# Reordering the start of the third graph-attention layer across the Vector, Scalar and Tensor engines, with an early Exp table load

A Trainium2 kernel in raw Bass, reviewed for correctness before it was run.

## The reference

~~~python
import numpy as np
import jax
import jax.numpy as jnp
def _softmax(x, axis=-1):
    return jax.nn.softmax(x, axis=axis)
def _gelu(x):
    return jax.nn.gelu(x, approximate=True)
def _silu(x):
    return jax.nn.silu(x)
def _sigmoid(x):
    return jax.nn.sigmoid(x)
def _layernorm(x, axis=-1, eps=1e-05):
    m = jnp.mean(x, axis=axis, keepdims=True)
    v = jnp.var(x, axis=axis, keepdims=True)
    return (x - m) / jnp.sqrt(v + eps)
def _scatter_add(tgt, idx, src, axis=0):
    return tgt.at[idx].add(src)
def _segment_sum(src, seg, n):
    return jax.ops.segment_sum(src, seg, n)
kernel_name = 'mk_gnn_resnorm_d2_gnn_r32_a4d7d7'
def setup_inputs(seed: int=0):
    np.random.seed(seed)
    _w = jnp.asarray
    def _rec_inputs():
        import jax
        import jax.numpy as jnp
        _gk = jax.random.key(seed)
        x = -0.0003713 + 1 * jax.random.normal(jax.random.fold_in(_gk, 1), (3125, 256), jnp.float32)
        _s = jax.random.randint(jax.random.fold_in(_gk, 2), (25000,), 0, 3125, jnp.int32)
        _d = jax.random.randint(jax.random.fold_in(_gk, 3), (25000,), 0, 3125, jnp.int32)
        _loop = jnp.arange(3125, dtype=jnp.int32)
        src = jnp.concatenate([_s, _d, _loop])
        dst = jnp.concatenate([_d, _s, _loop])
        _o = jnp.argsort(dst, stable=True)
        src = src[_o]
        dst = dst[_o]
        edge_attr_3 = -1.09012e-05 + 0.99985 * jax.random.normal(jax.random.fold_in(_gk, 11), (53125, 3), jnp.float32)
        return (x, src, dst, edge_attr_3)
    x, src, dst, edge_attr_3 = _rec_inputs()
    def _L0_gnn_setup():
        import jax, jax.numpy as jnp
        import numpy as np
        N = 50000
        E = 25000
        F_DIM = 256
        H = 4
        C = 64
        SLOPE = 0.2
        def gat_layer(x, src, dst, W, a_src, a_dst, bias, heads, out_ch):
            n = x.shape[0]
            xW = (x @ W).reshape(n, heads, out_ch)
            alpha_s = jnp.sum(xW * a_src, axis=-1)
            alpha_d = jnp.sum(xW * a_dst, axis=-1)
            e = jax.nn.leaky_relu(alpha_s[src] + alpha_d[dst], SLOPE)
            m = jax.ops.segment_max(e, dst, num_segments=n)
            w = jnp.exp(e - m[dst])
            z = jax.ops.segment_sum(w, dst, num_segments=n)
            alpha = w / z[dst]
            out = jax.ops.segment_sum(xW[src] * alpha[:, :, None], dst, num_segments=n)
            return out.reshape(n, heads * out_ch) + bias
        key = jax.random.key(seed)
        ks = jax.random.split(key, 11)
        s = 0.05
        return {'x': jax.random.normal(ks[0], (N, F_DIM), jnp.float32), 'edge_index': jax.random.randint(ks[1], (2, E), 0, N), 'W1': jax.random.normal(ks[2], (F_DIM, H * C), jnp.float32) * s, 'a_src1': jax.random.normal(ks[3], (H, C), jnp.float32) * s, 'a_dst1': jax.random.normal(ks[4], (H, C), jnp.float32) * s, 'b1': jnp.zeros((H * C,), jnp.float32), 'W2': jax.random.normal(ks[5], (H * C, F_DIM), jnp.float32) * s, 'a_src2': jax.random.normal(ks[6], (1, F_DIM), jnp.float32) * s, 'a_dst2': jax.random.normal(ks[7], (1, F_DIM), jnp.float32) * s, 'b2': jnp.zeros((F_DIM,), jnp.float32)}
    _L0_gnn_all = _L0_gnn_setup()
    _L0_gnn_in = {k: v for k, v in _L0_gnn_all.items() if k in ('W1', 'a_src1', 'a_dst1', 'b1', 'W2', 'a_src2', 'a_dst2', 'b2')}
    del _L0_gnn_all
    def _L1_gnn_setup():
        import jax, jax.numpy as jnp
        import numpy as np
        N = 50000
        E = 12500
        IN = 256
        H = 8
        D = 32
        EF = 3
        key = jax.random.key(seed)
        ks = jax.random.split(key, 8)
        x = jax.random.normal(ks[0], (N, IN), dtype=jnp.float32)
        edge_index = jax.random.randint(ks[1], (2, E), 0, N, dtype=jnp.int64)
        edge_attr = jax.random.normal(ks[2], (E, EF), dtype=jnp.float32)
        W = jax.random.normal(ks[3], (H * D, IN), dtype=jnp.float32) * np.float32(np.sqrt(2.0 / (IN + H * D)))
        a_src = jax.random.normal(ks[4], (H, D), dtype=jnp.float32) * np.float32(np.sqrt(2.0 / (H + D)))
        a_dst = jax.random.normal(ks[5], (H, D), dtype=jnp.float32) * np.float32(np.sqrt(2.0 / (H + D)))
        edge_W = jax.random.normal(ks[6], (H * D, EF), dtype=jnp.float32) * np.float32(np.sqrt(2.0 / (EF + H * D)))
        edge_b = jnp.zeros((H * D,), dtype=jnp.float32)
        bias = jnp.zeros((H * D,), dtype=jnp.float32)
        return {'x': x, 'W': W, 'a_src': a_src, 'a_dst': a_dst, 'edge_W': edge_W, 'edge_b': edge_b, 'bias': bias, 'edge_attr': edge_attr, 'edge_index': edge_index}
    _L1_gnn_all = _L1_gnn_setup()
    _L1_gnn_in = {k: v for k, v in _L1_gnn_all.items() if k in ('W', 'a_src', 'a_dst', 'edge_W', 'edge_b', 'bias')}
    del _L1_gnn_all
    return {'x': x, 'src': src, 'dst': dst, 'edge_attr_3': edge_attr_3, 'L0_gnn_W1': _L0_gnn_in['W1'], 'L0_gnn_a_src1': _L0_gnn_in['a_src1'], 'L0_gnn_a_dst1': _L0_gnn_in['a_dst1'], 'L0_gnn_b1': _L0_gnn_in['b1'], 'L0_gnn_W2': _L0_gnn_in['W2'], 'L0_gnn_a_src2': _L0_gnn_in['a_src2'], 'L0_gnn_a_dst2': _L0_gnn_in['a_dst2'], 'L0_gnn_b2': _L0_gnn_in['b2'], 'L1_gnn_W': _L1_gnn_in['W'], 'L1_gnn_a_src': _L1_gnn_in['a_src'], 'L1_gnn_a_dst': _L1_gnn_in['a_dst'], 'L1_gnn_edge_W': _L1_gnn_in['edge_W'], 'L1_gnn_edge_b': _L1_gnn_in['edge_b'], 'L1_gnn_bias': _L1_gnn_in['bias']}
def reference(x, src, dst, edge_attr_3, L0_gnn_W1, L0_gnn_a_src1, L0_gnn_a_dst1, L0_gnn_b1, L0_gnn_W2, L0_gnn_a_src2, L0_gnn_a_dst2, L0_gnn_b2, L1_gnn_W, L1_gnn_a_src, L1_gnn_a_dst, L1_gnn_edge_W, L1_gnn_edge_b, L1_gnn_bias):
    import jax
    import jax.numpy as jnp
    def _L0_gnn_ref(x, edge_index, W1, a_src1, a_dst1, b1, W2, a_src2, a_dst2, b2):
        import jax, jax.numpy as jnp
        import numpy as np
        N = 50000
        E = 25000
        F_DIM = 256
        H = 4
        C = 64
        SLOPE = 0.2
        def gat_layer(x, src, dst, W, a_src, a_dst, bias, heads, out_ch):
            n = x.shape[0]
            xW = (x @ W).reshape(n, heads, out_ch)
            alpha_s = jnp.sum(xW * a_src, axis=-1)
            alpha_d = jnp.sum(xW * a_dst, axis=-1)
            e = jax.nn.leaky_relu(alpha_s[src] + alpha_d[dst], SLOPE)
            m = jax.ops.segment_max(e, dst, num_segments=n)
            w = jnp.exp(e - m[dst])
            z = jax.ops.segment_sum(w, dst, num_segments=n)
            alpha = w / z[dst]
            out = jax.ops.segment_sum(xW[src] * alpha[:, :, None], dst, num_segments=n)
            return out.reshape(n, heads * out_ch) + bias
        loop = jnp.arange(N)
        src = jnp.concatenate([edge_index[0], loop])
        dst = jnp.concatenate([edge_index[1], loop])
        h = jax.nn.elu(gat_layer(x, src, dst, W1, a_src1, a_dst1, b1, H, C))
        return gat_layer(h, src, dst, W2, a_src2, a_dst2, b2, 1, F_DIM)
    def _L1_gnn_ref(x, W, a_src, a_dst, edge_W, edge_b, bias, edge_attr, edge_index):
        import jax, jax.numpy as jnp
        import numpy as np
        N = 50000
        E = 12500
        IN = 256
        H = 8
        D = 32
        EF = 3
        n = x.shape[0]
        h = (x @ W.T).reshape(n, H, D)
        src, dst = (edge_index[0], edge_index[1])
        h_src = h[src]
        h_dst = h[dst]
        alpha = jnp.einsum('ehd,hd->eh', h_src, a_src) + jnp.einsum('ehd,hd->eh', h_dst, a_dst)
        enc = jax.nn.relu(edge_attr @ edge_W.T + edge_b).reshape(-1, H, D)
        alpha = alpha + jnp.sum(enc * h_dst, axis=-1)
        alpha = jnp.where(alpha >= 0, alpha, 0.2 * alpha)
        amax = jax.ops.segment_max(alpha, dst, num_segments=n)
        ex = jnp.exp(alpha - amax[dst])
        denom = jax.ops.segment_sum(ex, dst, num_segments=n)
        attn = ex / jnp.maximum(denom[dst], 1e-10)
        out = jax.ops.segment_sum(h_src * attn[..., None], dst, num_segments=n)
        return out.reshape(n, H * D) + bias
    edge_index = jnp.stack([src, dst])
    x = _layernorm(x + _L0_gnn_ref(x, edge_index, L0_gnn_W1, L0_gnn_a_src1, L0_gnn_a_dst1, L0_gnn_b1, L0_gnn_W2, L0_gnn_a_src2, L0_gnn_a_dst2, L0_gnn_b2), axis=-1)
    x = _layernorm(x + _L1_gnn_ref(x, L1_gnn_W, L1_gnn_a_src, L1_gnn_a_dst, L1_gnn_edge_W, L1_gnn_edge_b, L1_gnn_bias, edge_attr_3, edge_index), axis=-1)
    return x
_drawn_inputs = setup_inputs
def setup_inputs(seed=0):
    import zlib
    import numpy as np
    out = dict(_drawn_inputs(seed))
    spreads = {'L0_gnn_b1': (0.0, 0.1),
     'L0_gnn_b2': (0.0, 0.1),
     'L1_gnn_edge_b': (0.0, 0.1),
     'L1_gnn_bias': (0.0, 0.1)}
    factors = {'L0_gnn_a_src1': 2.816, 'L0_gnn_a_dst1': 8.0, 'L0_gnn_a_src2': 8.0, 'L0_gnn_a_dst2': 31.93}
    for name, (base, spread) in spreads.items():
        noise = np.random.default_rng([zlib.crc32(name.encode()), seed]).standard_normal(out[name].shape)
        drawn = base * np.exp(spread * noise) if base else spread * noise
        out[name] = jnp.asarray(drawn.astype(out[name].dtype))
    for name, factor in factors.items():
        out[name] = (out[name] * factor).astype(out[name].dtype)
    return out
~~~

## The kernel before

This version passed the check below.

Parts that the change does not touch are left out, as marked.

~~~python
from contextlib import ExitStack
import concourse.bass as bass
from concourse import mybir
F32 = mybir.dt.float32
I32 = mybir.dt.int32
BF16 = mybir.dt.bfloat16
ALU = mybir.AluOpType
ACT = mybir.ActivationFunctionType
AX = mybir.AxisListType
P = 128
N = 3125
D = 256
E = 53125
BLOCKS = -(-N // P)
FULL = N // P
REST = N - FULL * P
TILES = -(-E // P)
SLOTS = TILES + BLOCKS - 1
B = 11
K = SLOTS // B
BPAD = 12
Q = SLOTS // 4
BIG = 1.0e30
FAR = 200000.0
RING = 3
ROWS = (4, 4, 3)
SHIFT = (0, 1, 0)
EPS = 1e-5
SLOPE = 0.2
SEED = 4
GATHERS = ((0, 4), (4, 8), (8, B))
FACES = ((0, 2), (2, 4), (4, 6), (6, 8), (8, 10), (10, B))
G = len(FACES)
assert SLOTS == B * K and SLOTS == 4 * Q and Q <= P
HEADS = (4, 1, 8)
CH = tuple(D // h for h in HEADS)
COLS = (CH[0] + 2, CH[1] + 2, CH[2] + 1)
VALS = tuple(h * c for h, c in zip(HEADS, COLS))
ROW = tuple(v + h for v, h in zip(VALS, HEADS))
VMAX, RMAX = max(VALS), max(ROW)
SELF = (True, True, False)
META = tuple(h + 3 for h in HEADS)
EARLY = (1, 1, 4)
HOTS = ((0, 6), (6, B))
TURNS = tuple((g, j, min(j + 2, hi)) for g, (lo, hi) in enumerate(HOTS) for j in range(lo, hi, 2))
OWNER = ("AVAAVAAVAAV", "VAAAAAAAAAA", "VAVAVAPAPAP")
OWN = tuple({e: tuple(s for s in range(B) if o[s] == e) for e in "VAP"} for o in OWNER)
LEAD = (3, 2, 2)
TROW = 8
XPART = 4
PAIRS = (BLOCKS + 1) // 2
READY = (range(0, 8), range(8, 14), range(14, 20), range(20, BLOCKS))
NR = len(READY)
BIASED = 11
LATE = B // 2
FIRST = 3
SOON = 17
CLEARED = ((0, 6), (6, B), (B, 18), (18, BLOCKS))
AHEAD = 11
PEN_F, PEN_B, PEN_L, PEN_R, START = range(5)
AT = (
    dict(links=1, finish=4, mask=5, scores=7, tops=10, hot=3, load=5,
         link=2, exp=5, weights=7, hotT=(4, 6), copy=9,
         endsT=0, cols=2, weightsT=6, hotP=range(0, 6), adst=5, scoresT=8),
    dict(links=1, finish=4, mask=5, scores=7, tops=10, hot=3, load=8,
         link=2, exp=5, weights=7, hotT=(4, 6), copy=8,
         endsT=0, cols=2, weightsT=6, hotP=range(0, 6), adst=5, scoresT=8),
    dict(links=2, finish=5, mask=10, scores=5, tops=10, hot=7, load=7,
         link=3, exp=6, weights=8, hotT=(3, 8), copy=9,
         endsT=1, cols=4, weightsT=7, hotP=(0, 1, 2, 5, 6, 7), adst=3, scoresT=8),
)
def faces(k):
# ... lines 73 to 76 left out
class Batch:
    def __init__(self, j, u):
        self.j, self.u = (j + u // RING), u % RING
        self.k = self.j * RING + self.u
    def after(self, n):
        return Batch(self.j, self.u + n)
def gat_kernel(nc, x, src, dst, edge_attr, w1, as1, ad1, b1, w2, as2, ad2, b2, w3, as3, ad3, edge_w, edge_b, b3, out):
    ctx = ExitStack()
    with ctx:
        def sb(name, shape, dt=F32):
            return ctx.enter_context(nc.sbuf_tensor(name, shape, dt))
        def dram(name, shape, dt=F32):
            return nc.dram_tensor(name, shape, dt, kind="Internal").ap()
        def sem(name):
            return ctx.enter_context(nc.semaphore(name))
        dst_pad = dram("dst_pad", (TILES * P,), I32)
        src_pad = dram("src_pad", (TILES * P,), I32)
        attr_pad = dram("attr_pad", (TILES * P * 3,))
        flags_d = dram("flags_d", (SLOTS, 5 * P))
        chain_d = dram("chain_d", (2, SLOTS))
        carry_d = dram("carry_d", (SLOTS, 2, P))
        attrT_d = dram("attrT_d", (9, SLOTS * P), BF16)
        loc_d = dram("loc_d", (SLOTS * P,), BF16)
        table = [dram(f"table{l}", (BLOCKS * P, ROW[l])) for l in range(3)]
        nodes = sb("nodes", [P, BLOCKS, D])
        sums = sb("sums", [P, BLOCKS * VMAX])
        late = sb("late", [P, (BLOCKS * 3 * D + RING * B * P) // 2])
        rows = sb("rows", [P, RING, B, RMAX])
        onehot = sb("onehot", [P, RING, B, P])
        onehotT = sb("onehotT", [P, RING, B * P], BF16)
        locb = sb("locb", [P, RING, B * P], BF16)
        flags = sb("flags", [8 * B, RING, 5, P])
        chain = sb("chain", [1, RING, 8 * (2 * B + 1)])
        carry = sb("carry", [P, RING, P])
        index_all = sb("index_all", [P, SLOTS], I32)
        blk = sb("blk", [1, K * BPAD], I32)
        ntab = sb("ntab", [P, BLOCKS, 16])
        dtab = sb("dtab", [P, BLOCKS, 8])
        dtab3 = sb("dtab3", [P, BLOCKS, 3, 8], BF16)
        score = sb("score", [P, 2, 8 * B])
        adsum = sb("adsum", [P, 8 * B])
        scoreT = sb("scoreT", [8 * B, 2, P])
        top = sb("top", [8 * B, 3, P])
        seg = sb("seg", [8 * B, P])
        expT = sb("expT", [8 * B, 2, P])
        runs = sb("runs", [P, 2, 8 * (B + 1)])
        linkrow = sb("linkrow", [P, 2, 8 * B])
        rise = sb("rise", [1, 8])
        drop = sb("drop", [1, 8])
        scale = sb("scale", [P, 8])
        wgt = sb("wgt", [P, RING, 8 * B])
        prod = sb("prod", [P, 2, 2 * D])
        dots = sb("dots", [P, RING, 8, B])
        wts = [sb(f"wts{l}", [P, 2, D + 2 * HEADS[l]]) for l in range(3)]
        bias = sb("bias", [P, 3, D])
        edgew3 = sb("edgew3", [P, D], BF16)
        ident = sb("ident", [P, P])
        identb = sb("identb", [P, P], BF16)
        pidx = sb("pidx", [P, 1])
        ones = sb("ones", [P, 1])
        eps = sb("eps", [P, 1])
        qzr = sb("qzr", [P, 3 * BLOCKS * 4])
        flat = rows[:, :, :, :].rearrange("p r s c -> p (r s c)")
        at = [B * RMAX]
        def tile(*shape):
            n = 1
            for d in shape:
                n *= d
            at[0] += n
            t = flat[:, at[0] - n:at[0]]
            if len(shape) == 1:
                return t
            return t.rearrange("p (u c) -> p u c", u=shape[0]) if len(shape) == 2 else t.rearrange(
                "p (u c n) -> p u c n", u=shape[0], c=shape[1])
        qz = qzr[:, :].rearrange("p (i b h) -> p i b h", i=3, b=BLOCKS)
        zr = qzr[:, 0:BLOCKS * 8].rearrange("p (b h) -> p b h", b=BLOCKS)
        yin, yT, trow = tile(3, D), tile(3, 2, P), tile(TROW, RMAX)
        work3, expo = tile(3, D), tile(3, D)
        edgew = prod[0:4, 0, 0:D]
        edgew_p = prod[0:4, 1, 0:3 * D // 2].bitcast(BF16).rearrange("p (i f) -> p i f", i=3)
        stats = sb("stats", [P, 2, 6])
        shift = sb("shift", [P, BLOCKS])
        meanvar = sb("meanvar", [P, BLOCKS, 2])
        rstd = sb("rstd", [P, BLOCKS])
        lateb = late[:, :].bitcast(BF16)
        hnode3 = lateb[:, 0:BLOCKS * 3 * D].rearrange("p (b i f) -> p b i f", b=BLOCKS, i=3)
        attrT = lateb[:, BLOCKS * 3 * D:].rearrange("p (r f) -> p r f", r=RING)
        hdiff = prod[:, :, :].rearrange("p r c -> p (r c)").rearrange("p (r c) -> p r c", c=D)
        def diff_of(b):
            return hdiff[:, b % 3, :] if b < B else sums[:, b * VALS[2]:b * VALS[2] + D]
        selfs = [late[:, BLOCKS * 3 * D // 2 - BLOCKS * w:BLOCKS * 3 * D // 2].rearrange("p (b c) -> p b c", b=BLOCKS)
                 for w in (VALS[0], D + 1)]
        rows3 = late[:, 0:B * RMAX].rearrange("p (s c) -> p s c", s=B)
        def part(at, n, p=Q):
            return late[0:p, at:at + n]
        flg = part(0, 4 * 5 * P).rearrange("p (c t e) -> p c t e", c=4, t=5)
        attr_g = part(2560, 1536).rearrange("p (c e j) -> p c e j", c=4, j=3)
        attr_p = part(4096, 1536 * 3 // 2).bitcast(BF16).rearrange("p (i c j e) -> p i c j e", i=3, c=4, j=3)
        loc_b = part(6400, 256).bitcast(BF16)
        car = part(10752, 512).rearrange("p (c e) -> p c e", c=4)
        iota = part(11264, P, P)
        dst_g = part(6656, 512).bitcast(I32)
# ... lines 179 to 207 left out
        bank = [ctx.enter_context(nc.psum_tensor(f"bank{i}", [P, 512], F32)) for i in range(8)]
        ps_hot, ps_T, ps_e = bank[0], bank[1], bank[2]
        ps_hotb = [[bank[i][:, :].bitcast(BF16) for i in two] for two in ((0, 7), (0, 7), (0, 0))]
        AD, WT, QT, FAC = 0, 264, 352, 440
        ps_left, ps_right = ps_T[0:1, 256:256 + 8 * (B + 1)], ps_T[0:1, 352:352 + 8 * B]
        ps_col = ps_T[0:8 * B, 440:442]
        LINES = 8 * B
        ps_leftw = ps_T[:, 256:256 + 8 * (B + 1)].rearrange("p (h s) -> p h s", h=8)
        ps_rightw = ps_T[:, 352:352 + LINES]
        LAST, NEXT, FIRST_T = 0, 1, 2
# ... lines 218 to 223 left out
        names = (
            "hot hotp hotT "
            "ad sc1 sc2 sc3 sc "
            "scT scp top0 topf top "
# ... lines 228 to 315 left out
        MARKS = {}
        block = ctx.enter_context(nc.Block())
        @block.vector
        def _(dve):
            v = nc.vector
            seeded(dve, "hot sc1 sc2 sc3 sc top0 topf top runl runr fresh rdrop seg1 seg diff mask "
                        "resc mulv add prod dot tad biased h3 selfq selfz selfr e5 e6 e7 e8 sum stat aggr rst shf norm")
            regs = block_regs(dve, "blk_dve")
# ... lines 324 to 331 left out
            def ones_cols(l):
                H, V, C = HEADS[l], COLS[l], CH[l]
# ... lines 334 to 340 left out
            def products(l):
                H = HEADS[l]
# ... lines 343 to 531 left out
            for l in range(3):
                H, C, V, VV = HEADS[l], CH[l], COLS[l], VALS[l]
# ... lines 534 to 558 left out
                else:
# ... lines 560 to 572 left out
                    for b in range(split, B):
                        split3(b)
                def hot(t, l=l):
                    kk = l * K + t.k
                    need(dve, "hotp", 2 * (kk - 2))
# ... lines 578 to 580 left out
                    dve.wait_ge(s_early[l][t.u], (t.j + 1) * (16 * EARLY[l]))
                    done(v.tensor_scalar(onehotT[:, t.u, :], locb[:, t.u, :], pidx[:, :], None, ALU.is_equal), "hot")
                def scores(t, l=l, H=H, VV=VV):
                    kk = l * K + t.k
# ... lines 585 to 607 left out
                def tops(t, l=l, H=H):
                    kk = l * K + t.k
                    R = H * B
# ... lines 611 to 623 left out
                def tops2(t, l=l, H=H):
                    kk = l * K + t.k
                    R = H * B
# ... lines 627 to 645 left out
                def finish_tops(t, l=l, H=H):
                    kk = l * K + t.k
                    R = H * B
# ... lines 649 to 659 left out
                def mask(t, l=l, H=H):
                    kk = l * K + t.k
                    R = H * B
# ... lines 663 to 700 left out
                def dot2(t, i):
# ... lines 702 to 706 left out
                    done(v.tensor_reduce(dots[:, t.u, :, lo:hi].rearrange("p h s -> p s h"),
                                         prod[:, i % 2, 0:(hi - lo) * D].rearrange("p (s h c) -> p s h c", h=8, c=CH[2]),
                                         AX.X, ALU.add), "dot")
                def bias_add(b, l=l):
                    if b == 0:
                        dve.wait_ge(s_bias, 16 * 3)
# ... lines 713 to 740 left out
                def period(t, left, l=l):
                    n1, n2, n3, n4 = (t.after(i) for i in (1, 2, 3, 4))
                    rescale(t, left)
                    if l == 2 and t.k == 0:
                        hot(n3)
                    plan = faces(t.k) if l == 2 else []
                    for s in range(B):
# ... lines 748 to 758 left out
                        if left > 1 and s + LEAD[l] - B in OWN[l]["V"]:
                            mul(n1, s + LEAD[l] - B)
                        if s == AT[l]["hot"]:
                            if l < 2 and left > 3:
                                hot(n3)
                            elif l == 2 and left > 4:
                                hot(n4)
                        now = [(k, i) for p, k, i in plan if p + 1 == s]
                        for k, i in now:
# ... lines 768 to 778 left out
                        if l == 0 and s in (3, 9) and 0 <= 2 * (t.k - 3) + s // 9 < BLOCKS:
                            bias_add(2 * (t.k - 3) + s // 9)
                        if l == 2 and left in (2, 3) and BIASED + (3 - left) * B + s < BLOCKS:
                            bias_add(BIASED + (3 - left) * B + s)
                        for g in ready_after(t, s):
                            if l < 2:
                                self_weights(l, g)
                            else:
                                last_weights(g)
                        if left == 1:
                            early_blocks(s)
                        for k, i in now:
                            dot2(Batch(k // RING, k % RING), i)
                    for p, k, i in plan:
                        if p == B - 1:
                            dots_of(Batch(k // RING, k % RING), i)
                kk = l * K
                if l:
                    need(dve, "link", kk)
                    need(dve, "rdrop", kk)
                done(v.memset(runs[:, :, :], -BIG), "fresh")
                t0, t1, t2 = (Batch(0, k) for k in range(3))
                def dots_of(t, *groups):
                    for i in groups:
                        dot(t, i)
                        dot2(t, i)
                hot(t0)
                hot(t1)
                if l == 2:
                    for b in range(B, SOON):
                        split3(b)
                hot(t2)
                if l == 2:
                    scores_out()
                if l == 0:
                    edge_parts()
                    ch(v.memset(sums[:, :], 0.0))
                if l < 2:
                    for f in (scores, tops, tops2, links, finish_tops, mask):
                        f(t0)
                    if l == 0:
                        edge_weights()
                else:
                    for i in range(G):
                        dots_of(t0, i)
                        for b in splits_with(i):
                            split3(b)
                    for b in range(0, 5):
                        bias_add(b)
                    scores(t0)
                    for b in range(5, 7):
                        bias_add(b)
                    tops(t0)
                    tops2(t0)
                    dots_of(t1, 0)
                    for b in range(7, 9):
                        bias_add(b)
                    dots_of(t1, 1)
                    links(t0)
                    for b in range(9, BIASED):
                        bias_add(b)
                    dots_of(t1, 2)
                    finish_tops(t0)
                    dots_of(t1, 3)
                for s in range(LEAD[l]):
                    if s in OWN[l]["V"]:
                        mul(t0, s)
                if l == 2:
                    dots_of(t1, 4, 5)
                scores(t1)
                tops(t1)
                tops2(t1)
                if l == 1:
                    dve.wait_ge(p_pool, 26)
                if l == 2:
                    need(dve, "zero", len(CLEARED))
                load(t0)
                batches(dve, period)
            last_weights(NR - 1)
            last = range(0)
            for two in twos + [range(0)]:
                for b in two:
                    if b >= AHEAD:
                        residual2(b)
                if two and two[-1] >= AHEAD:
                    statistics(two, BLOCKS)
                if last and last[0] >= 6:
                    closing(last)
                last = two
        @block.sync
        def _(sp):
            left = TILES * P - E
            last = TILES - left
            sp.wait_ge(p_pool, 1)
            for lo, hi in ((0, 112), (112, P - 1)):
                sp.dma_start(dst_all[lo:hi, :], dst[lo * TILES:hi * TILES].rearrange("(p t) -> p t", t=TILES)
                             ).then_inc(s_dst, 16)
            sp.dma_start(dst_all[P - 1:P, 0:last], dst[(P - 1) * TILES:E].rearrange("(a n) -> a n", a=1)
                         ).then_inc(s_dst, 16)
            for i, a in enumerate((as1, ad1)):
                sp.dma_start(avec[0][:, i, :], a.rearrange("h c -> (h c)").partition_broadcast(P)).then_inc(s_avec[0], 16)
            sp.dma_start(dst_pad[0:E], dst).then_inc(s_dpad, 16)
            sp.wait_ge(p_pool, 3)
            sp.dma_start(dst_pad[E:].rearrange("(a n) -> a n", a=1), tail_i[:, 0:left]).then_inc(s_dpad, 16)
            sp.dma_start(src_pad[0:E], src).then_inc(s_pad, 16)
            sp.dma_start(src_pad[E:].rearrange("(a n) -> a n", a=1), tail_i[:, P:P + left]).then_inc(s_pad, 16)
            sp.dma_start(wts[1][:, :, 0:D], w2.rearrange("(c p) n -> p c n", p=P)).then_inc(s_w, 16)
            sp.dma_start(w3in, w3.rearrange("(c p) n -> p c n", p=P)).then_inc(s_w, 16)
            sp.wait_ge(p_pool, 8)
            sp.dma_start(attr_pad[0:3 * E], edge_attr.rearrange("e j -> (e j)")).then_inc(s_apad, 16)
            sp.dma_start(attr_pad[3 * E:].rearrange("(a n) -> a n", a=1), tail_f[:, 0:3 * left]).then_inc(s_apad, 16)
# ... lines 890 to 914 left out
            for l in range(3):
                H = HEADS[l]
                def early(t, l=l):
                    if t.k >= RING:
                        need(sp, "hot", l * K + t.k - 2)
                        if l == 2:
                            need(sp, "encp", (t.k - 2) * G)
# ... lines 922 to 994 left out
        def _(pool):
# ... lines 996 to 1020 left out
            g.memset(wide_id, 0.0).then_inc(p_pool, 1)
            g.memset(eps[:, :], EPS).then_inc(p_pool, 1)
            g.iota(iota[:, :], [[1, P]], base=0, channel_multiplier=0,
                   allow_small_or_imprecise_dtypes=True).then_inc(p_pool, 1)
# ... lines 1025 to 1062 left out
            for l in range(3):
# ... lines 1064 to 1093 left out
                def mul(t, s, l=l):
                    H, V = HEADS[l], COLS[l]
# ... lines 1096 to 1100 left out
                def self_mul(b, l=l):
                    H = HEADS[l]
# ... lines 1103 to 1131 left out
                def period(t, left, l=l):
                    for s in OWN[l]["P"]:
                        mul(t, s)
                    if left > ROWS[l]:
                        gather(t.after(ROWS[l]))
                    if left == 2:
                        finished(0)
# ... lines 1139 to 1145 left out
        def _(act):
# ... lines 1147 to 1157 left out
            fetch(1)
            seeded(act, "link hotT scp rrise rscale exp w mula enc yT tval ex h2 std norm2 selfx zero")
            def clip(b):
                need(act, "e6", b + 1)
# ... lines 1162 to 1164 left out
            def exponent(b):
                need(act, "e7", b + 1)
                need(act, "e8", b - 2)
                done(a.activation(expo[:, b % 3, :], work3[:, b % 3, :], ACT.Exp, scale=-1.0), "ex")
            def turned(l, b):
                base = l * BLOCKS
# ... lines 1171 to 1186 left out
            def deviation(blocks, first):
                need(act, "aggr", first + blocks[-1] + 1)
                done(a.activation(rstd[:, blocks[0]:blocks[-1] + 1], meanvar[:, blocks[0]:blocks[-1] + 1, 1],
                                  ACT.Sqrt, bias=eps[:, :]), "std")
            def split2(b):
                need(act, "h1", b + 1)
# ... lines 1193 to 1203 left out
            for l in range(3):
                H, C, V = HEADS[l], CH[l], COLS[l]
# ... lines 1206 to 1221 left out
                else:
                    rows_on(l, range(B - 5, BLOCKS + 4))
                def hotT(t, g, l=l):
                    kk = l * K + t.k
                    lo, hi = HOTS[g]
                    need(act, "hotp", 2 * kk + g + 1)
                    need(act, "agg", (kk - 2) * B)
                    done(a.copy(onehot[:, t.u, lo:hi, :].rearrange("p s e -> p (s e)"),
                                ps_hotb[l][g][:, 0:(hi - lo) * P]), "hotT")
                def scores(t, l=l, H=H):
                    kk = l * K + t.k
# ... lines 1233 to 1244 left out
                def rescale(t, l=l, H=H):
# ... lines 1246 to 1250 left out
                    need(act, "fac", kk)
                    done(a.activation(scale[0:1, 0:H], rise[0:1, 0:H], ACT.Exp, scale=-1.0), "rscale")
                def expw(t, l=l, H=H):
                    kk = l * K + t.k
                    n = 2 if SELF[l] else 1
                    need(act, "diff", kk + 1)
                    done(a.activation(expT[0:H * B, 0:n, :], expT[0:H * B, 0:n, :], ACT.Exp), "exp")
                def weights(t, l=l, H=H, V=V):
                    kk = l * K + t.k
# ... lines 1260 to 1264 left out
                def mul(t, s, l=l, H=H, V=V):
# ... lines 1266 to 1270 left out
                    done(i, "mula")
                def encode(t, i):
                    n = t.k * G + i
                    w = (FACES[i][1] - FACES[i][0]) * D
# ... lines 1275 to 1277 left out
                def period(t, left, l=l):
                    n1, n2 = t.after(1), t.after(2)
                    plan = faces(t.k) if l == 2 else []
                    for s in range(B):
# ... lines 1282 to 1291 left out
                        for p, k, i in plan:
                            if p == s:
                                encode(Batch(k // RING, k % RING), i)
                        if s + LEAD[l] in OWN[l]["A"]:
                            mul(t, s + LEAD[l])
                        if left > 1 and s + LEAD[l] - B in OWN[l]["A"]:
                            mul(n1, s + LEAD[l] - B)
                        if left > 2 and s in AT[l]["hotT"]:
                            hotT(n2, AT[l]["hotT"].index(s))
                        if l == 1 and left == 2 and s > 6:
                            self_scale(2 * s - 14)
                            self_scale(2 * s - 13)
                        if l == 1 and left == 1 and 0 < s:
                            self_scale(s + 7)
                        if l < 2 and left == 1:
                            rows_on(l + 1, (s - 5,))
                def self_scale(b):
                    for i, r in enumerate(READY):
                        if b == r[0]:
                            need(act, "selfq", NR + i + 1)
                    if b == 0:
                        act.wait_ge(s_self[1], 16)
                    done(a.activation(selfs[1][:, b, 0:D], selfs[1][:, b, 0:D], ACT.Copy, scale=qz[:, 0, b, 0:1]), "selfx")
                def encodes(t, *groups):
                    for i in groups:
                        encode(t, i)
                def clear(i):
                    need(act, "selfz", 2 * NR)
                    need(act, "self2", BLOCKS)
                    if i > 1:
                        need(act, "h3", BLOCKS)
                    lo, hi = (VALS[2] * b for b in CLEARED[i])
                    done(a.activation(sums[:, lo:hi], ones[:, :].to_broadcast([P, hi - lo]), ACT.Copy, scale=0.0), "zero")
                t0, t1 = Batch(0, 0), Batch(0, 1)
                if l < 2:
                    for t in (t0, t1):
                        for g in range(2):
                            hotT(t, g)
                    for f in (scores, link, rescale, expw, weights):
                        f(t0)
                    if l == 0:
                        for i, b in enumerate((b1, b2, b3)):
                            nc.scalar.dma_start(bias[:, i, :], b.partition_broadcast(P)).then_inc(s_bias, 16)
                else:
                    for b in range(B, SOON):
                        split2(b)
                    for i in range(G):
                        encode(t0, i)
                        for b in splits_with(i):
                            split2(b)
                        if i in (0, G - 1):
                            clear(0 if i == 0 else 1)
                    scores(t0)
                    clear(2)
                    hotT(t0, 0)
                    encodes(t1, 0)
                    clear(3)
                    hotT(t0, 1)
                    encodes(t1, 1)
                    link(t0)
                    rescale(t0)
                    hotT(t1, 0)
                    encodes(t1, 2)
                    expw(t0)
                    hotT(t1, 1)
                    encodes(t1, 3)
                    weights(t0)
                for s in range(LEAD[l]):
                    if s in OWN[l]["A"]:
                        mul(t0, s)
                if l == 2:
                    encodes(t1, 4, 5)
                scores(t1)
                batches(act, period)
                if l == 1:
                    for b in range(B + 7, BLOCKS):
                        self_scale(b)
            for j in range(PAIRS + 1):
                if j < PAIRS:
                    deviation(twos[j], BLOCKS)
                for b in twos[j - 1] if j else ():
                    need(act, "shf", j)
                    done(a.activation(nodes[:, b, :], nodes[:, b, :], ACT.Identity, bias=shift[:, b:b + 1],
                                      scale=rstd[:, b:b + 1]), "norm2")
        @block.tensor
        def _(pe):
            m = nc.tensor
            seeded(pe, "hotp ad scT endp fac col wp agg facep encp yTp yp")
            regs = block_regs(pe, "blk_pe")
            pe.wait_ge(p_pool, 10)
            def boundaries():
                pe.wait_ge(p_dve, MARKS["COUNT_DONE"])
                m.matmul(ps_hot[0:BLOCKS - 1, 0:TILES], counts[:, 0, :], dst_allf, start=True, stop=True).then_inc(p_pe, 1)
                m.matmul(ps_e[0:BLOCKS - 1, 0:1], counts[:, 1, :], ones[:, :], start=True, stop=True).then_inc(p_pe, 1)
            def slot_blocks():
                pe.wait_ge(p_dve, MARKS["GT_DONE"])
                m.matmul(ps_T[0:1, 0:K * BPAD], ones[0:BLOCKS - 1, :], slot_gt, start=True, stop=True).then_inc(p_pe, 1)
                for c in range(4):
                    m.matmul(ps_hot[0:Q, c:c + 1], slot_gt2[:, c * Q:(c + 1) * Q], ones[0:BLOCKS - 1, :],
                             start=True, stop=True).then_inc(p_pe, 1)
            def turn_w3():
                pe.wait_ge(p_dve, MARKS["TILE_DONE"])
                pe.wait_ge(s_w, 32)
                for c in range(2):
                    for o in range(2):
                        m.transpose(bank[0][:, c * D + o * P:c * D + (o + 1) * P], w3in[:, o, c * P:(c + 1) * P],
                                    ident[:, :]).then_inc(p_pe, 1)
            def neighbours():
                pe.wait_ge(p_pool, 24)
                pe.wait_ge(p_dve, MARKS["KEY_DONE"])
                for i, (near, far, col) in enumerate(((-1, Q - 1, 0), (1, 1 - Q, 1))):
                    edge = (lastx, firstx)[i]
                    o = ps_e[0:Q, 8 + 4 * i:12 + 4 * i]
                    m.matmul(o, wide_id[0:Q, P + near:P + near + Q], edge[:, 1 - col:5 - col], start=True, stop=False
# ... lines 1406 to 1444 left out
            for l in range(3):
                H, C, V, VV = HEADS[l], CH[l], COLS[l], VALS[l]
                base = l * BLOCKS
                rows_through(l, range(-BLOCKS, BLOCKS) if l == 0 else range(B - 5, BLOCKS))
                if l == 0:
                    pe.wait_ge(p_dve, MARKS["WA_DONE"])
                def hot(t, g, l=l):
                    for i, turn_ in enumerate(TURNS):
                        if turn_[0] == g:
                            hot_turn(t, i)
                def hot_turn(t, i, l=l):
# ... lines 1456 to 1458 left out
                    if i == 0:
                        need(pe, "hot", kk + 1)
                    if first == lo:
                        need(pe, "hotT", 2 * kk + g - (1 if l < 2 else 0))
                    for s in range(first, end):
                        r = m.transpose(ps_hotb[l][g][:, (s - lo) * P:(s - lo + 1) * P], onehotT[:, t.u, s * P:(s + 1) * P],
# ... lines 1465 to 1467 left out
                def adst(t, l=l, H=H):
                    kk = l * K + t.k
                    need(pe, "hot", kk + 1)
                    need(pe, "w", kk - 1)
                    need(pe, "resc", kk - 1)
# ... lines 1473 to 1478 left out
                    done(r, "ad")
                def scoresT(t, l=l, H=H):
                    kk = l * K + t.k
                    if not SELF[l]:
# ... lines 1483 to 1527 left out
                def sum_slot(t, s, l=l, VV=VV):
                    i = (l * K + t.k) * B + s
                    if s == 0:
                        need(pe, "hotT", 2 * (l * K + t.k) + 2)
                    weighted(pe, l, t.k, s)
                    need(pe, "add", i + 1 - len(ps_sum[l]))
                    done(m.matmul(sum_bank(l, t, s)[:, 0:VV], onehot[:, t.u, s, :], rows_of(l, t)[:, s, 0:VV],
                                  start=True, stop=True), "agg")
                def encode(t, i):
                    n = t.k * G + i
                    if i == 0:
                        pe.wait_ge(s_early[2][t.u], (t.j + 1) * 16 * EARLY[2])
                        need(pe, "hot", 2 * K + t.k + 1)
                    need(pe, "enc", n)
                    lo, hi = FACES[i]
                    for s in range(lo, hi):
                        r = m.matmul(ps_enc[:, (s - lo) * D:(s - lo + 1) * D], attrT[:, t.u, s * P:(s + 1) * P],
                                     edgew3[:, :], start=True, stop=True)
                    done(r, "facep")
                    need(pe, "prod", n - 1)
                    for s in range(lo, hi):
                        b = pe.snap(regs[t.u][s], min_val=0, max_val=BLOCKS - 1)
                        for j in range(3):
                            r = m.matmul(ps_hdst[i % 2][:, (s - lo) * D:(s - lo + 1) * D],
                                         onehotT[:, t.u, s * P:(s + 1) * P],
                                         hnode3[:, bass.ds(b, 1), j, :].rearrange("p a f -> p (a f)"),
                                         start=(j == 0), stop=(j == 2))
                    done(r, "encp")
                def load(t):
                    pe.load(regs[t.u], blk[0:1, bass.ds(t.k * BPAD, B)])
                def small(t, s, left, l=l):
                    n1, n2 = t.after(1), t.after(2)
                    if left > 1:
                        if s == AT[l]["endsT"]:
                            endsT(n1)
                        if s == AT[l]["cols"]:
                            cols(n1)
                            factor(n1)
                        if s == AT[l]["weightsT"]:
                            weightsT(n1)
                    if left > 2:
                        if s in AT[l]["hotP"]:
                            hot_turn(n2, AT[l]["hotP"].index(s))
                        if s == AT[l]["adst"]:
                            adst(n2)
                        if s == AT[l]["scoresT"]:
                            scoresT(n2)
                def period(t, left, l=l):
                    n3, n4 = t.after(3), t.after(4)
                    if left > 3 and l < 2:
                        load(n3)
                    for s in range(B):
                        if l == 2:
                            small(t, s, left)
                        sum_slot(t, s)
                        if l < 2:
                            small(t, s, left)
                            if left == 1:
                                rows_through(l + 1, (s - 5,))
                            continue
                        if t.k == 0 and s == 5:
                            load(n3)
                        for p, k, i in faces(t.k):
                            if p == s:
                                encode(Batch(k // RING, k % RING), i)
                        if left > 4 and s == B - 1:
                            load(n4)
                if l < 2:
                    need(pe, "tad", l + 1)
                t0, t1, t2 = (Batch(0, k) for k in range(3))
                if l < 2:
                    for t in (t0, t1):
                        for g in range(2):
                            hot(t, g)
                    for t in (t0, t1, t2):
                        load(t)
                    adst(t0)
                    for f in (scoresT, endsT, cols, factor):
                        f(t0)
                    adst(t1)
                    weightsT(t0)
                    scoresT(t1)
                else:
                    need(pe, "h3", B)
                    pe.wait_ge(s_parts, 16 * 21)
                    load(t0)
                    for i in range(G):
                        encode(t0, i)
                    need(pe, "tad", l + 1)
                    adst(t0)
                    scoresT(t0)
                    load(t1)
                    need(pe, "h3", BLOCKS)
                    hot(t0, 0)
                    encode(t1, 0)
                    hot(t0, 1)
                    encode(t1, 1)
                    endsT(t0)
                    hot(t1, 0)
                    encode(t1, 2)
                    cols(t0)
                    factor(t0)
                    hot(t1, 1)
                    encode(t1, 3)
                    weightsT(t0)
                    encode(t1, 4)
                    encode(t1, 5)
                    adst(t1)
                    scoresT(t1)
                    load(t2)
                batches(pe, period)
_INS = ("x", "src", "dst", "edge_attr_3", "L0_gnn_W1", "L0_gnn_a_src1", "L0_gnn_a_dst1", "L0_gnn_b1", "L0_gnn_W2",
        "L0_gnn_a_src2", "L0_gnn_a_dst2", "L0_gnn_b2", "L1_gnn_W", "L1_gnn_a_src", "L1_gnn_a_dst", "L1_gnn_edge_W",
        "L1_gnn_edge_b", "L1_gnn_bias")
def kernel(**inputs):
    import numpy as np
    import concourse.bacc as bacc
    from concourse.bass_utils import run_bass_kernel_spmd
    nc = bacc.Bacc("TRN2", target_bir_lowering=False, num_devices=1)
    arrays, args = {}, []
    for name in _INS:
        a = np.ascontiguousarray(inputs[name])
        arrays[f"in_{name}"] = a
        args.append(nc.dram_tensor(f"in_{name}", a.shape, mybir.dt.from_np(a.dtype), kind="ExternalInput").ap())
    out = nc.dram_tensor("out", (N, D), F32, kind="ExternalOutput").ap()
    gat_kernel(nc, *args, out)
    r = run_bass_kernel_spmd(nc, [arrays], core_ids=[0])
    return r.results[0]["out"]
~~~

## The change

The change shortens the start-up of layer 2 (the edge-feature layer), where three engines prepare batches `t0` and `t1` before the steady loop. Batch `t1`'s edge encodes and dot products move earlier, so they fill the gaps while `t0` passes through its chain of scores, tops, links, exponent and weights. The bias additions of blocks 6 to 10 move behind that chain, and `scoresT(t1)` moves into the first period so that the first aggregation does not wait for it. A one-element Exp activation into a new `warm` tile brings the table switch forward, off the critical path.

~~~diff
--- before.py
+++ after.py
@@ -132,8 +132,9 @@
         edgew3 = sb("edgew3", [P, D], BF16)
         ident = sb("ident", [P, P])
         identb = sb("identb", [P, P], BF16)
         pidx = sb("pidx", [P, 1])
+        warm = sb("warm", [1, 1])
         ones = sb("ones", [P, 1])
         eps = sb("eps", [P, 1])
         qzr = sb("qzr", [P, 3 * BLOCKS * 4])
         flat = rows[:, :, :, :].rearrange("p r s c -> p (r s c)")
@@ -822,30 +823,28 @@
                     for i in range(G):
                         dots_of(t0, i)
                         for b in splits_with(i):
                             split3(b)
-                    for b in range(0, 5):
+                    dots_of(t1, 0, 1)
+                    for b in range(0, 4):
                         bias_add(b)
                     scores(t0)
-                    for b in range(5, 7):
+                    for b in range(4, 6):
                         bias_add(b)
                     tops(t0)
                     tops2(t0)
-                    dots_of(t1, 0)
-                    for b in range(7, 9):
-                        bias_add(b)
-                    dots_of(t1, 1)
+                    dots_of(t1, 2)
                     links(t0)
-                    for b in range(9, BIASED):
-                        bias_add(b)
-                    dots_of(t1, 2)
+                    dots_of(t1, 3)
                     finish_tops(t0)
-                    dots_of(t1, 3)
+                    dots_of(t1, 4)
                 for s in range(LEAD[l]):
                     if s in OWN[l]["V"]:
                         mul(t0, s)
                 if l == 2:
-                    dots_of(t1, 4, 5)
+                    dots_of(t1, 5)
+                    for b in range(6, BIASED):
+                        bias_add(b)
                 scores(t1)
                 tops(t1)
                 tops2(t1)
                 if l == 1:
@@ -1340,28 +1339,30 @@
                         for b in splits_with(i):
                             split2(b)
                         if i in (0, G - 1):
                             clear(0 if i == 0 else 1)
+                    encodes(t1, 0)
+                    hotT(t0, 0)
+                    clear(2)
+                    encodes(t1, 1)
+                    hotT(t0, 1)
+                    clear(3)
+                    a.activation(warm[:, :], eps[0:1, :], ACT.Exp)
                     scores(t0)
-                    clear(2)
-                    hotT(t0, 0)
-                    encodes(t1, 0)
-                    clear(3)
-                    hotT(t0, 1)
-                    encodes(t1, 1)
+                    encodes(t1, 2)
+                    hotT(t1, 0)
                     link(t0)
                     rescale(t0)
-                    hotT(t1, 0)
-                    encodes(t1, 2)
+                    encodes(t1, 3)
                     expw(t0)
                     hotT(t1, 1)
-                    encodes(t1, 3)
+                    encodes(t1, 4)
                     weights(t0)
                 for s in range(LEAD[l]):
                     if s in OWN[l]["A"]:
                         mul(t0, s)
                 if l == 2:
-                    encodes(t1, 4, 5)
+                    encodes(t1, 5)
                 scores(t1)
                 batches(act, period)
                 if l == 1:
                     for b in range(B + 7, BLOCKS):
@@ -1576,8 +1577,10 @@
                     n3, n4 = t.after(3), t.after(4)
                     if left > 3 and l < 2:
                         load(n3)
                     for s in range(B):
+                        if l == 2 and t.k == 0 and s == 1:
+                            scoresT(t.after(1))
                         if l == 2:
                             small(t, s, left)
                         sum_slot(t, s)
                         if l < 2:
@@ -1614,27 +1617,26 @@
                     for i in range(G):
                         encode(t0, i)
                     need(pe, "tad", l + 1)
                     adst(t0)
-                    scoresT(t0)
                     load(t1)
                     need(pe, "h3", BLOCKS)
+                    encode(t1, 0)
                     hot(t0, 0)
-                    encode(t1, 0)
+                    encode(t1, 1)
                     hot(t0, 1)
-                    encode(t1, 1)
+                    scoresT(t0)
+                    encode(t1, 2)
+                    hot(t1, 0)
                     endsT(t0)
-                    hot(t1, 0)
-                    encode(t1, 2)
+                    encode(t1, 3)
                     cols(t0)
                     factor(t0)
                     hot(t1, 1)
-                    encode(t1, 3)
+                    encode(t1, 4)
                     weightsT(t0)
-                    encode(t1, 4)
                     encode(t1, 5)
                     adst(t1)
-                    scoresT(t1)
                     load(t2)
                 batches(pe, period)
 _INS = ("x", "src", "dst", "edge_attr_3", "L0_gnn_W1", "L0_gnn_a_src1", "L0_gnn_a_dst1", "L0_gnn_b1", "L0_gnn_W2",
         "L0_gnn_a_src2", "L0_gnn_a_dst2", "L0_gnn_b2", "L1_gnn_W", "L1_gnn_a_src", "L1_gnn_a_dst", "L1_gnn_edge_W",
~~~

## The check

The check is the build for the chip, then a run in the instruction-level simulator with its race detector on. The run must end, and the outputs must be finite and agree with the reference within bounds. The ways it can end:

A. it passes
B. a data race: two accesses to the same memory (SBUF, PSUM or DRAM) that nothing orders, a PSUM bank conflict among them
C. a semaphore race: a wait that different increments can meet, or an increment or clear that is not ordered with a wait and can change what the wait sees
D. deadlock or hang: instructions wait on each other for ever, whether the build finds the cycle, the simulator stops, or the run times out
E. NaN or inf turns up in an output or on the way
F. wrong values: finite, but they differ from the reference by more than the check allows
G. a read of memory that was never written or still holds another tile's data, or an access out of bounds
H. the build refuses the kernel: no space, an operand or instruction that the hardware rules do not allow, or a check of the builder such as low-precision accumulation
I. the chip stops the program with an error

## The review, before the run

Every edge between engines is a counted semaphore (`need`/`done`). The risks are a cycle, or an ordering that used to follow only from program order. Here K = 40, B = 11 and G = 6; layer 2 starts at kk = 2K = 80.

**Encode ring.** PE `encode` n waits `need(pe, "enc", n)` and `need(pe, "prod", n - 1)`.
- `encode(t1, 0)` to `encode(t1, 5)` are n = 6..11.
- The new ACT order (`encodes(t1, 0)`, `hotT(t0, 0)`, `encodes(t1, 1)`, …) supplies each `enc` in time.
- DVE's dots supply each `prod` in time: n = 11 needs 10, which is `dots_of(t1, 3)`.
- No cycle found.

**One-hot transposes.** Both halves use bank 0 in layer 2. `need(pe, "hotT", 2 * kk + g …)` is met in the new order on PE and ACT. Safe.

**Score chain of t0.** It runs DVE `scores`, PE `scoresT`, ACT `scores`, `tops`, `endsT`, `link`/`links`, `cols`, `finish_tops`, `expw`, `weightsT`, `weights`. The interleaved encodes need only earlier steps. Safe.

**`scoresT(t1)` at s == 1.** ACT `scores(t1)` and DVE `tops(t1)` now wait until PE has finished slot 0.
- Slot 0 needs `mul(t0, 0)`, which DVE issues before `scores(t1)`.
- It also needs the `hotT` of `t1`, which ACT has already issued.
- One encode of `t2` at slot 0 needs enc 12 and prod 11, both available.
- Two encodes there would need an ACT encode queued behind `scores(t1)`, which is a cycle. `faces` is not shown, so some deadlock risk remains.

**Bank 2 (`ps_e`): the least trusted place.** The offsets `AD, WT, QT, FAC = 0, 264, 352, 440` look like one bank divided up. `adst` writes AD, `weightsT` writes WT and ACT `weights` reads WT. `adst` guards itself with `need(pe, "w", kk - 1)`.
- Steady state: `adst(n2)` in period t has kk = t+2 and waits for t+1 completions of `w`. That covers batch t, whose `weightsT` was the last one issued. Correct.
- Layer-2 prologue: `weightsT(t0)` precedes `adst(t1)`. There kk = 81, so the wait is w ≥ 80. That covers only the earlier layers; `weights(t0)` makes it 81.
- Before the change, `encode(t1, 5)` closed this gap. It needs enc ≥ 11, which is ACT's `encodes(t1, 4, 5)`, first face, issued after `weights(t0)`. PE therefore reached `adst(t1)` only after `weights(t0)`.
- After the change, ACT runs `encodes(t1, 4)` and then `weights(t0)`. PE runs `weightsT(t0)`, `encode(t1, 5)`, `adst(t1)`. Enc 11 is now reached before `weights(t0)`, and prod 10 comes from `dots_of(t1, 3)`, before `finish_tops(t0)`. The `hot` and `resc` waits are already met.
- Nothing visible now orders ACT's read of WT against PE's write of AD. The columns are disjoint, but the Trainium skill (page "PSUM — Partial Sum Buffer") says two engines in one bank and quadrant collide whatever the columns. The `w` wait in `adst` appears to exist for exactly this.
- In time the read probably ends first, since one encode lies between. Only a detector that checks ordering would see it, and this check has one.

**Rest of bank 2.** DVE's rescale of `t0` reads FAC after `scores(t1)`, which waits for `adst(t1)`. `adst(t2)` at s = 3 waits for it. Safe.

**Bank 1.** `scoresT(t1)` still follows `weightsT(t0)`, hence `finish_tops(t0)`. Safe.

**`sums` clears.** All four still precede DVE's `need(dve, "zero", len(CLEARED))`. Safe.

**`warm`.** It is written once and never read. `eps` is set by Pool and already read by `deviation`. The visible SBUF tiles total about 212.5 KB against roughly 213 KB usable, so four more bytes should fit.

**Numerics.** Blocks 0..10 still get their bias once, and the arithmetic is unchanged.

Chances: A 17%, B 67%, C 1%, D 9%, E 1%, F 1%, G 1%, H 2%, I 1%.
Forecast: B.

## The result

The version failed with a data race.

~~~text
PsumBankConflict: PSUM bank conflict (core 0): PE WRITE(bank2) and the earlier Activation READ(bank2) both use PSUM bank 2, partitions 0-31, and nothing orders them: the earlier instruction is Activation instruction #2798 and engine PE is only synchronized with Activation instructions through #2797. Two engines may not access one 2048-byte PSUM bank within the same 32-partition quadrant at the same time, reads included and whether or not their bytes overlap (here partitions 0-127 on Activation and 0-127 on PE): the bank is one single-ported RAM per partition and the hardware does not arbitrate. On trn2 the NEFF runs to completion and NRT reports TRAINIUM_NC_ERROR_TYPE_PSUM_COLLISION (NRT_EXEC_COMPLETED_WITH_ERR, code 1004), a colliding read can return corrupted data and a colliding Activation or DVE write is mostly dropped; measured for every pairing of a PE write, an Activation read or write and a DVE read or write in one block, clean across quadrants and across banks. Order the two with a semaphore wait, or put them on different banks. (neuron-cc's scheduler fences such pairs, in a pass concourse does not run; Tile serializes the accesses to each PSUM bank.)
Prior Instruction I-35633 : ACT TensorCopy wait:S[ev_wp]>=85 out=[dt.float32@wgt_set:[[264, 128], [1, 88]]] in=[dt.float32@bank2_set+264:[[512, 128], [1, 88]]]  update:S[ev_w]++1
Current Instruction I-54400 :  PE Matmult out=[dt.float32@bank2_set:[[512, 128], [1, 24]]] in=[dt.bfloat16@dtab3_set:R[PE_tmp_54398][[600, 128], [1, 24]], dt.bfloat16@onehotT_set+1408:[[4224, 128], [1, 128]]] start_tensor_calc=True stop_tensor_calc=True tile_size=(128, 128) tile_position=(0, 0) 
~~~

## The repair

A later version passed the same check. Against the failing version:

~~~diff
--- before.py
+++ after.py
@@ -1629,18 +1629,19 @@
                     hot(t1, 0)
                     endsT(t0)
                     encode(t1, 3)
                     cols(t0)
                     factor(t0)
                     hot(t1, 1)
                     encode(t1, 4)
                     weightsT(t0)
                     encode(t1, 5)
+                    need(pe, "w", l * K + 1)
                     adst(t1)
                     load(t2)
                 batches(pe, period)
 _INS = ("x", "src", "dst", "edge_attr_3", "L0_gnn_W1", "L0_gnn_a_src1", "L0_gnn_a_dst1", "L0_gnn_b1", "L0_gnn_W2",
         "L0_gnn_a_src2", "L0_gnn_a_dst2", "L0_gnn_b2", "L1_gnn_W", "L1_gnn_a_src", "L1_gnn_a_dst", "L1_gnn_edge_W",
         "L1_gnn_edge_b", "L1_gnn_bias")
 def kernel(**inputs):
     import numpy as np
     import concourse.bacc as bacc
~~~

## Why

The two instructions in the message can be identified from their operands.

- **The earlier one** is the ScalarE copy from `bank2_set+264`, 88 columns, into `wgt` at offset 0. Offset 264 is `WT` and 88 is 8 × 11, so it fills ring slot 0. Its wait, `S[ev_wp]>=85`, fits 81 plus `SEED = 4`. The 81st batch is kk = 80, the first of layer 2. This is ACT's `weights(t0)`.
- **The later one** is a PE matmul from `dtab3` and `onehotT_set+1408` into the first 24 columns of bank 2. 1408 is 11 × 128, so it reads ring slot 1, aggregation slot 0. This is the first matmul of `adst(t1)`, kk = 81.

`AD` and `WT` share bank 2 on disjoint columns. Both instructions span partitions 0-127, so the checker requires an order between them.

`adst` carries a guard, `need(pe, "w", kk - 1)`. It is right wherever `adst` of a batch is issued before `weightsT` of the batch in front of it. The steady loop does that: in layer 2, `adst=3` comes before `weightsT=7`. The prologue of layers 0 and 1 does it too: `adst(t1)`, then `weightsT(t0)`. The prologue of layer 2 has the opposite order: `weightsT(t0)` first, `adst(t1)` afterwards. There the guard waits for w ≥ 80, all of it from earlier layers, while `weights(t0)` makes it 81.

The old version had the same short guard and passed, because a different wait closed the gap. PE reached `adst(t1)` through `encode(t1, 5)`, which is n = 6 + 5 = 11 and runs `need(pe, "enc", n)`.
- ACT's eleventh encode is face 4 of `t1`.
- In the old ACT order that face sat in `encodes(t1, 4, 5)`, after `weights(t0)`. Meeting enc ≥ 11 therefore implied that `weights(t0)` had completed.

The change puts `encodes(t1, 4)` in front of `weights(t0)` and leaves only `encodes(t1, 5)` behind it. Now enc ≥ 11 is met one step too early. The message agrees: PE is synchronized with Activation only through #2797, and the copy is #2798, the next instruction. The other wait in `encode(t1, 5)`, prod ≥ 10, comes from DVE's `dots_of(t1, 3)`, which precedes `finish_tops(t0)` and so implies nothing about `weights(t0)`.

The repair is one line, `need(pe, "w", l * K + 1)`, before `adst(t1)`. With l = 2 it waits for w ≥ 81, the completion of `weights(t0)`. This is a real ordering, a PE wait on the reader's own increment (`update:S[ev_w]++1`), so it cures the fault. It closes no cycle: `weights(t0)` waits for `weightsT(t0)`, and ACT's `encodes(t1, 4)` in front of it waits for PE's `encode(t1, 4)`. Both stand earlier in PE's order than the new wait. The repaired version passed.

The other lines have nothing to do with this conflict: `warm`, the moved `bias_add` loops, the DVE order of dots, the swapped `clear` and `hotT` calls, and `scoresT(t1)` moving to s == 1. All of them are still in the passing version. On PE, `encode(t1, 4)` also moved before `weightsT(t0)`. By the counts, the ACT move alone loses the order even with the old PE order (not run).

The evidence does not settle whether the two accesses overlapped in time. The message reports a missing order. It also does not show the cost of the new wait.

## On a chip

Yes, if the two accesses meet: the Trainium skill's page "PSUM — Partial Sum Buffer" says a PE write and a ScalarE read in one bank and quadrant raise `PSUM_COLLISION` (status 1004) even on disjoint columns, and that the colliding read mostly returns wrong data, which here would be the weights of `t0`. Whether they would meet is not shown: four matmuls of `encode(t1, 5)` (`FACES[5]` is one slot) lie between PE's `enc` wait on ScalarE and `adst(t1)`.

## The review in hindsight

The review was right in letter, bank, instruction pair and mechanism. The deciding step was not stopping at the presence of a guard in `adst`. It put kk = 81 into `need(pe, "w", kk - 1)`, got w ≥ 80, and saw that `weights(t0)` is number 81.

It then asked what had protected the old version. It found the incidental wait: "It needs enc ≥ 11, which is ACT's `encodes(t1, 4, 5)`, first face, issued after `weights(t0)`". Counting the same wait in the new ACT order showed that the protection was gone. The checker's "only synchronized … through #2797", with the copy at #2798, is the same finding.

It also checked PE's remaining waits (prod 10, hot, resc) before saying that nothing visible ordered the pair. Its largest remaining doubt, a deadlock through the hidden `faces`, did not come about: the repaired version keeps `scoresT(t1)` at s == 1 and passes.

## What to carry to other kernels

When instructions are reordered on several engines, list for each pair on one PSUM bank the wait that orders it, and check that it covers that very access and not only an earlier neighbour in the same queue. A guard written as "batch minus one" can be enough in one issue order and too short in another, so put numbers into it again in every prologue whose order differs from the steady loop. Disjoint columns give no protection: the skill's PSUM page counts bank and 32-partition quadrant.
